# Slot loop of the fused Mamba scan and attention: placement of the carried-state copy and of the decay exponentials

A Trainium2 kernel in Tile, reviewed for correctness before it was run.

## The reference

~~~python
import numpy as np
import jax
import jax.numpy as jnp
def _softmax(x, axis=-1):
    return jax.nn.softmax(x, axis=axis)
def _gelu(x):
    return jax.nn.gelu(x, approximate=True)
def _silu(x):
    return jax.nn.silu(x)
def _sigmoid(x):
    return jax.nn.sigmoid(x)
def _layernorm(x, axis=-1, eps=1e-5):
    m = jnp.mean(x, axis=axis, keepdims=True)
    v = jnp.var(x, axis=axis, keepdims=True)
    return (x - m) / jnp.sqrt(v + eps)
def _scatter_add(tgt, idx, src, axis=0):
    return tgt.at[idx].add(src)
def _segment_sum(src, seg, n):
    return jax.ops.segment_sum(src, seg, n)
kernel_name = 'mk_conv_attn_hybrid_d2_conv_nchw128_12d5b2'
def setup_inputs(seed: int = 0):
    np.random.seed(seed)
    _w = jnp.asarray
    def _rec_inputs():
        import jax
        import jax.numpy as jnp
        _gk = jax.random.key(seed)
        x = -0.0005207 + 1.001 * jax.random.normal(jax.random.fold_in(_gk, 1), (4, 128, 64, 64), jnp.float32)
        return x
    x = _rec_inputs()
    def _L0_conv_setup():
        import jax, jax.numpy as jnp
        import numpy as np
        EPS = 1e-05
        def _ln(x, w, b):
            mu = x.mean(-1, keepdims=True)
            var = x.var(-1, keepdims=True)
            return (x - mu) / jnp.sqrt(var + EPS) * w + b
        def _mamba(xc, in_proj_w, conv1d_w, conv1d_b, x_proj_w, dt_proj_w, dt_proj_b, A_log, D_skip, out_proj_w):
            Bc, H, W, D = xc.shape
            L = H * W
            di = conv1d_b.shape[0]
            N = A_log.shape[1]
            R = dt_proj_w.shape[1]
            u = xc.reshape(Bc, L, D)
            xz = u @ in_proj_w.T
            xin, z = jnp.split(xz, 2, axis=-1)
            xin = jnp.transpose(xin, (0, 2, 1))
            xin = jnp.pad(xin, ((0, 0), (0, 0), (3, 0)))
            xin = jax.lax.conv_general_dilated(xin, conv1d_w[:, None, :], (1,), 'VALID', feature_group_count=di, dimension_numbers=('NCH', 'OIH', 'NCH'))
            xin = jax.nn.silu(xin + conv1d_b[None, :, None])
            xin = jnp.transpose(xin, (0, 2, 1))
            x_dbl = xin @ x_proj_w.T
            dt, Bm, Cm = jnp.split(x_dbl, [R, R + N], axis=-1)
            delta = jax.nn.softplus(dt @ dt_proj_w.T + dt_proj_b)
            A = -jnp.exp(A_log)
            dA = jnp.exp(delta[..., None] * A)
            dBu = delta[..., None] * Bm[:, :, None, :] * xin[..., None]
            def step(h, inp):
                dA_t, dBu_t, C_t = inp
                h = dA_t * h + dBu_t
                y = jnp.einsum('bdn,bn->bd', h, C_t)
                return (h, y)
            h0 = jnp.zeros((Bc, di, N), dA.dtype)
            _, ys = jax.lax.scan(step, h0, (jnp.transpose(dA, (1, 0, 2, 3)), jnp.transpose(dBu, (1, 0, 2, 3)), jnp.transpose(Cm, (1, 0, 2))))
            y = jnp.transpose(ys, (1, 0, 2)) + D_skip * xin
            out = y * jax.nn.silu(z) @ out_proj_w.T
            return out.reshape(Bc, H, W, D)
        key = jax.random.key(seed)
        ks = jax.random.split(key, 12)
        B, C, H, W = (4, 128, 64, 64)
        D = C // 4
        di, N, R = (2 * D, 16, 2)
        s = 0.05
        return {'x': jax.random.normal(ks[0], (B, C, H, W), jnp.float32), 'ln_w': jnp.ones((C,), jnp.float32), 'ln_b': jnp.zeros((C,), jnp.float32), 'lc_fc1_w': jax.random.normal(ks[1], (C, 1, 3, 3), jnp.float32) * s, 'lc_fc1_b': jnp.zeros((C,), jnp.float32), 'lc_ln_w': jnp.ones((C,), jnp.float32), 'lc_ln_b': jnp.zeros((C,), jnp.float32), 'lc_fc2_w': jax.random.normal(ks[2], (C, C), jnp.float32) * s, 'lc_fc2_b': jnp.zeros((C,), jnp.float32), 'in_proj_w': jax.random.normal(ks[3], (2 * di, D), jnp.float32) * s, 'conv1d_w': jax.random.normal(ks[4], (di, 4), jnp.float32) * s, 'conv1d_b': jnp.zeros((di,), jnp.float32), 'x_proj_w': jax.random.normal(ks[5], (R + 2 * N, di), jnp.float32) * s, 'dt_proj_w': jax.random.normal(ks[6], (di, R), jnp.float32) * s, 'dt_proj_b': jnp.zeros((di,), jnp.float32), 'A_log': jax.random.uniform(ks[7], (di, N), jnp.float32), 'D_skip': jnp.ones((di,), jnp.float32), 'out_proj_w': jax.random.normal(ks[8], (D, di), jnp.float32) * s, 'proj_w': jax.random.normal(ks[9], (C, C), jnp.float32) * s, 'proj_b': jnp.zeros((C,), jnp.float32), 'skip_scale': jnp.ones((1,), jnp.float32)}
    _L0_conv_all = _L0_conv_setup()
    _L0_conv_in = {k: v for k, v in _L0_conv_all.items() if k in ('ln_w', 'ln_b', 'lc_fc1_w', 'lc_fc1_b', 'lc_ln_w', 'lc_ln_b', 'lc_fc2_w', 'lc_fc2_b', 'in_proj_w', 'conv1d_w', 'conv1d_b', 'x_proj_w', 'dt_proj_w', 'dt_proj_b', 'A_log', 'D_skip', 'out_proj_w', 'proj_w', 'proj_b', 'skip_scale', )}
    del _L0_conv_all
    def _L1_attn_setup():
        import jax, jax.numpy as jnp
        import numpy as np
        E = 128
        H = 4
        D = E // H
        key = jax.random.key(seed)
        ks = jax.random.split(key, 5)
        b, n = (4, 4096)
        x = jax.random.normal(ks[0], (b, n, E), dtype=jnp.float32)
        W_qkv = jax.random.normal(ks[1], (E, 3 * E), dtype=jnp.float32) * (1.0 / np.sqrt(E))
        b_qkv = jax.random.normal(ks[2], (3 * E,), dtype=jnp.float32) * 0.01
        W_proj = jax.random.normal(ks[3], (E, E), dtype=jnp.float32) * (1.0 / np.sqrt(E))
        b_proj = jax.random.normal(ks[4], (E,), dtype=jnp.float32) * 0.01
        return {'x': x, 'W_qkv': W_qkv, 'b_qkv': b_qkv, 'W_proj': W_proj, 'b_proj': b_proj}
    _L1_attn_all = _L1_attn_setup()
    _L1_attn_in = {k: v for k, v in _L1_attn_all.items() if k in ('W_qkv', 'b_qkv', 'W_proj', 'b_proj', )}
    del _L1_attn_all
    def _L1_ffn_setup():
        import jax, jax.numpy as jnp
        import numpy as np
        B, N, D, C, E, K = (8, 8192, 128, 128, 8, 2)
        key = jax.random.key(seed)
        k0, k1, k2 = jax.random.split(key, 3)
        x = jax.random.normal(k0, (B, N, D), dtype=jnp.float32)
        router_w = jax.random.normal(k1, (D, E), dtype=jnp.float32) * 0.05
        router_b = jnp.zeros((E,), dtype=jnp.float32)
        expert_w = jax.random.normal(k2, (E, D, C), dtype=jnp.float32) * (1.0 / np.sqrt(D))
        expert_b = jnp.zeros((E, C), dtype=jnp.float32)
        return {'x': x, 'router_w': router_w, 'router_b': router_b, 'expert_w': expert_w, 'expert_b': expert_b}
    _L1_ffn_all = _L1_ffn_setup()
    _L1_ffn_in = {k: v for k, v in _L1_ffn_all.items() if k in ('router_w', 'router_b', 'expert_w', 'expert_b', )}
    del _L1_ffn_all
    return {
        "x": x,
        "L0_conv_ln_w": _L0_conv_in["ln_w"],
        "L0_conv_ln_b": _L0_conv_in["ln_b"],
        "L0_conv_lc_fc1_w": _L0_conv_in["lc_fc1_w"],
        "L0_conv_lc_fc1_b": _L0_conv_in["lc_fc1_b"],
        "L0_conv_lc_ln_w": _L0_conv_in["lc_ln_w"],
        "L0_conv_lc_ln_b": _L0_conv_in["lc_ln_b"],
        "L0_conv_lc_fc2_w": _L0_conv_in["lc_fc2_w"],
        "L0_conv_lc_fc2_b": _L0_conv_in["lc_fc2_b"],
        "L0_conv_in_proj_w": _L0_conv_in["in_proj_w"],
        "L0_conv_conv1d_w": _L0_conv_in["conv1d_w"],
        "L0_conv_conv1d_b": _L0_conv_in["conv1d_b"],
        "L0_conv_x_proj_w": _L0_conv_in["x_proj_w"],
        "L0_conv_dt_proj_w": _L0_conv_in["dt_proj_w"],
        "L0_conv_dt_proj_b": _L0_conv_in["dt_proj_b"],
        "L0_conv_A_log": _L0_conv_in["A_log"],
        "L0_conv_D_skip": _L0_conv_in["D_skip"],
        "L0_conv_out_proj_w": _L0_conv_in["out_proj_w"],
        "L0_conv_proj_w": _L0_conv_in["proj_w"],
        "L0_conv_proj_b": _L0_conv_in["proj_b"],
        "L0_conv_skip_scale": _L0_conv_in["skip_scale"],
        "L1_attn_W_qkv": _L1_attn_in["W_qkv"],
        "L1_attn_b_qkv": _L1_attn_in["b_qkv"],
        "L1_attn_W_proj": _L1_attn_in["W_proj"],
        "L1_attn_b_proj": _L1_attn_in["b_proj"],
        "L1_ffn_router_w": _L1_ffn_in["router_w"],
        "L1_ffn_router_b": _L1_ffn_in["router_b"],
        "L1_ffn_expert_w": _L1_ffn_in["expert_w"],
        "L1_ffn_expert_b": _L1_ffn_in["expert_b"],
    }
def reference(x, L0_conv_ln_w, L0_conv_ln_b, L0_conv_lc_fc1_w, L0_conv_lc_fc1_b, L0_conv_lc_ln_w, L0_conv_lc_ln_b, L0_conv_lc_fc2_w, L0_conv_lc_fc2_b, L0_conv_in_proj_w, L0_conv_conv1d_w, L0_conv_conv1d_b, L0_conv_x_proj_w, L0_conv_dt_proj_w, L0_conv_dt_proj_b, L0_conv_A_log, L0_conv_D_skip, L0_conv_out_proj_w, L0_conv_proj_w, L0_conv_proj_b, L0_conv_skip_scale, L1_attn_W_qkv, L1_attn_b_qkv, L1_attn_W_proj, L1_attn_b_proj, L1_ffn_router_w, L1_ffn_router_b, L1_ffn_expert_w, L1_ffn_expert_b):
    import jax
    import jax.numpy as jnp
    def _L0_conv_ref(x, ln_w, ln_b, lc_fc1_w, lc_fc1_b, lc_ln_w, lc_ln_b, lc_fc2_w, lc_fc2_b, in_proj_w, conv1d_w, conv1d_b, x_proj_w, dt_proj_w, dt_proj_b, A_log, D_skip, out_proj_w, proj_w, proj_b, skip_scale):
        import jax, jax.numpy as jnp
        import numpy as np
        EPS = 1e-05
        def _ln(x, w, b):
            mu = x.mean(-1, keepdims=True)
            var = x.var(-1, keepdims=True)
            return (x - mu) / jnp.sqrt(var + EPS) * w + b
        def _mamba(xc, in_proj_w, conv1d_w, conv1d_b, x_proj_w, dt_proj_w, dt_proj_b, A_log, D_skip, out_proj_w):
            Bc, H, W, D = xc.shape
            L = H * W
            di = conv1d_b.shape[0]
            N = A_log.shape[1]
            R = dt_proj_w.shape[1]
            u = xc.reshape(Bc, L, D)
            xz = u @ in_proj_w.T
            xin, z = jnp.split(xz, 2, axis=-1)
            xin = jnp.transpose(xin, (0, 2, 1))
            xin = jnp.pad(xin, ((0, 0), (0, 0), (3, 0)))
            xin = jax.lax.conv_general_dilated(xin, conv1d_w[:, None, :], (1,), 'VALID', feature_group_count=di, dimension_numbers=('NCH', 'OIH', 'NCH'))
            xin = jax.nn.silu(xin + conv1d_b[None, :, None])
            xin = jnp.transpose(xin, (0, 2, 1))
            x_dbl = xin @ x_proj_w.T
            dt, Bm, Cm = jnp.split(x_dbl, [R, R + N], axis=-1)
            delta = jax.nn.softplus(dt @ dt_proj_w.T + dt_proj_b)
            A = -jnp.exp(A_log)
            dA = jnp.exp(delta[..., None] * A)
            dBu = delta[..., None] * Bm[:, :, None, :] * xin[..., None]
            def step(h, inp):
                dA_t, dBu_t, C_t = inp
                h = dA_t * h + dBu_t
                y = jnp.einsum('bdn,bn->bd', h, C_t)
                return (h, y)
            h0 = jnp.zeros((Bc, di, N), dA.dtype)
            _, ys = jax.lax.scan(step, h0, (jnp.transpose(dA, (1, 0, 2, 3)), jnp.transpose(dBu, (1, 0, 2, 3)), jnp.transpose(Cm, (1, 0, 2))))
            y = jnp.transpose(ys, (1, 0, 2)) + D_skip * xin
            out = y * jax.nn.silu(z) @ out_proj_w.T
            return out.reshape(Bc, H, W, D)
        B, C, H, W = x.shape
        Dc = C // 4
        xp = jnp.transpose(x, (0, 2, 3, 1))
        xn = _ln(xp, ln_w, ln_b)
        inp = xn
        y = jnp.transpose(xn, (0, 3, 1, 2))
        h = jax.lax.conv_general_dilated(y, lc_fc1_w, (1, 1), 'SAME', feature_group_count=C, dimension_numbers=('NCHW', 'OIHW', 'NCHW'))
        h = h + lc_fc1_b[None, :, None, None]
        h = jnp.transpose(_ln(jnp.transpose(h, (0, 2, 3, 1)), lc_ln_w, lc_ln_b), (0, 3, 1, 2))
        h = jax.nn.gelu(h, approximate=False)
        h = jnp.einsum('bchw,oc->bohw', h, lc_fc2_w) + lc_fc2_b[None, :, None, None]
        y = y + h
        x_norm = _ln(jnp.transpose(y, (0, 2, 3, 1)), ln_w, ln_b)
        chunks = x_norm.reshape(B, H, W, 4, Dc)
        chunks = jnp.transpose(chunks, (3, 0, 1, 2, 4)).reshape(4 * B, H, W, Dc)
        m = _mamba(chunks, in_proj_w, conv1d_w, conv1d_b, x_proj_w, dt_proj_w, dt_proj_b, A_log, D_skip, out_proj_w) + skip_scale * chunks
        cat = jnp.transpose(m.reshape(4, B, H, W, Dc), (1, 2, 3, 0, 4)).reshape(B, H, W, C)
        out = _ln(inp + cat, ln_w, ln_b) @ proj_w.T + proj_b
        return jnp.transpose(out, (0, 3, 1, 2))
    def _L1_attn_ref(x, W_qkv, b_qkv, W_proj, b_proj):
        import jax, jax.numpy as jnp
        import numpy as np
        E = 128
        H = 4
        D = E // H
        b, n, e = x.shape
        qkv = (x @ W_qkv + b_qkv).reshape(b, n, H, D, 3)
        qkv = jnp.transpose(qkv, (4, 0, 2, 1, 3))
        q, k, v = (qkv[0], qkv[1], qkv[2])
        scale = 1.0 / np.float32(np.sqrt(e))
        scores = jnp.einsum('bhnd,bhmd->bhnm', q, k) * scale
        att = jax.nn.softmax(scores, axis=-1)
        out = jnp.einsum('bhnm,bhmd->bhnd', att, v)
        out = jnp.transpose(out, (0, 2, 1, 3)).reshape(b, n, e)
        return out @ W_proj + b_proj
    def _L1_ffn_ref(x, router_w, router_b, expert_w, expert_b):
        import jax, jax.numpy as jnp
        import numpy as np
        B, N, D, C, E, K = (8, 8192, 128, 128, 8, 2)
        router_probs = jax.nn.softmax(x @ router_w + router_b, axis=-1)
        top_p, top_i = jax.lax.top_k(router_probs, K)
        top_p = top_p / jnp.sum(top_p, axis=-1, keepdims=True)
        expert_out = jnp.einsum('bnd,edc->bnec', x, expert_w) + expert_b
        gathered = jnp.take_along_axis(expert_out, top_i[..., None], axis=2)
        return jnp.einsum('bnk,bnkc->bnc', top_p, gathered)
    def _gn(v, G=32, eps=1e-5):
        B_, C_, H_, W_ = v.shape
        g = v.reshape(B_, G, C_ // G, H_, W_)
        m = jnp.mean(g, axis=(2, 3, 4), keepdims=True)
        s = jnp.var(g, axis=(2, 3, 4), keepdims=True)
        return ((g - m) / jnp.sqrt(s + eps)).reshape(v.shape)
    def _ln_c(v, eps=1e-6):
        m = jnp.mean(v, axis=1, keepdims=True)
        s = jnp.var(v, axis=1, keepdims=True)
        return (v - m) / jnp.sqrt(s + eps)
    def _ln_t(v, eps=1e-5):
        m = jnp.mean(v, axis=-1, keepdims=True)
        s = jnp.var(v, axis=-1, keepdims=True)
        return (v - m) / jnp.sqrt(s + eps)
    def _to_tokens(v):
        B_, C_, H_, W_ = v.shape
        return v.reshape(B_, C_, H_ * W_).transpose(0, 2, 1)
    def _from_tokens(t, like):
        B_, C_, H_, W_ = like.shape
        return t.transpose(0, 2, 1).reshape(B_, C_, H_, W_)
    x = x + _L0_conv_ref(_gn(x), L0_conv_ln_w, L0_conv_ln_b, L0_conv_lc_fc1_w, L0_conv_lc_fc1_b, L0_conv_lc_ln_w, L0_conv_lc_ln_b, L0_conv_lc_fc2_w, L0_conv_lc_fc2_b, L0_conv_in_proj_w, L0_conv_conv1d_w, L0_conv_conv1d_b, L0_conv_x_proj_w, L0_conv_dt_proj_w, L0_conv_dt_proj_b, L0_conv_A_log, L0_conv_D_skip, L0_conv_out_proj_w, L0_conv_proj_w, L0_conv_proj_b, L0_conv_skip_scale)
    t = _to_tokens(x)
    t = t + _L1_attn_ref(_ln_t(t), L1_attn_W_qkv, L1_attn_b_qkv, L1_attn_W_proj, L1_attn_b_proj)
    t = t + _L1_ffn_ref(_ln_t(t), L1_ffn_router_w, L1_ffn_router_b, L1_ffn_expert_w, L1_ffn_expert_b)
    x = _from_tokens(t, x)
    return x
~~~

## The kernel before

This version passed the check below.

Parts that the change does not touch are left out, as marked.

~~~python
from collections import deque
from contextlib import ExitStack
import concourse.bass as bass
import concourse.tile as tile
from concourse import mybir
from concourse.masks import make_identity
from concourse._compat import with_exitstack
F32 = mybir.dt.float32
F32R = mybir.dt.float32r
I32 = mybir.dt.int32
AF = mybir.ActivationFunctionType
ALU = mybir.AluOpType
AX = mybir.AxisListType
PSUM = bass.MemoryType.PSUM
P = 128
C = 128
EPS = 1e-5
BLK = 512
NT = BLK // P
IMG = 64
DI = 64
NST = 16
DH = 32
NH = 4
NE = 8
ATT_SCALE = 1.0 / (128.0**0.5)
SCORE_MAX = 50.0
VALUE_MAX = 1e12
@with_exitstack
def conv_mamba_attn_moe_kernel(ctx: ExitStack, tc: tile.TileContext, t: dict):
    nc = tc.nc
    x, out = t["x"], t["out"]
    B, _, L = x.shape
    NB = L // BLK
    NTILE = L // P
    ROWS = BLK // IMG
    const = ctx.enter_context(tc.tile_pool(name="const", bufs=1))
    small = ctx.enter_context(tc.tile_pool(name="small", bufs=4))
    dram = ctx.enter_context(tc.tile_pool(name="dram", bufs=2, space=bass.MemoryType.DRAM))
    tsave = dram.tile([B, P, NTILE * C], F32, name="tsave", bufs=1)
    setup = ExitStack()
    scratch = setup.enter_context(tc.tile_pool(name="scratch", bufs=1))
    def load(name, shape=None, src=None, eng=nc.sync, pool=const):
        src = t[name] if src is None else src
        w = pool.tile(list(shape or src.shape), F32, name=f"w_{name}")
        eng.dma_start(out=w, in_=src)
        return w
    ident = const.tile([P, P], F32, name="ident")
    make_identity(nc, ident)
    ones = const.tile([1, P], F32, name="ones")
    nc.gpsimd.memset(ones, 1.0)
    mhalf = const.tile([P, NT], F32, name="mhalf")
    nc.gpsimd.memset(mhalf, -0.5)
    rev = const.tile([P, NE], F32, name="rev")
# ... lines 55 to 69 left out
    taps = const.tile([P, 9, P], F32, name="taps")
    for k in range(9):
        nc.vector.tensor_scalar_mul(taps[:, k, :], ident, fc1w[:, k : k + 1])
    inxc = const.tile([P, 2, P], F32, name="inxc")
# ... lines 74 to 76 left out
    amat = const.tile([P, NST], F32, name="amat")
    nc.scalar.activation(amat, alog, AF.Exp)
    nc.vector.tensor_scalar_mul(amat, amat, -1.0)
    wdt = const.tile([P, P], F32, name="wdt")
    crow = const.tile([P, C], F32, name="crow")
    general = const.tile([1, 1], I32, name="general")
    with (
        tc.tile_pool(name="bound", bufs=1) as bd,
        tc.tile_pool(name="ps_w", bufs=2, space=PSUM) as ps_w,
    ):
        pw = ps_w.tile([P, P], F32, name="pw")
        nc.tensor.matmul(pw, lhsT=xdt, rhs=dtT, start=True, stop=True)
        nc.vector.tensor_copy(wdt, pw)
        pw = ps_w.tile([P, P], F32, name="pw")
        nc.tensor.matmul(pw[0:1, :], lhsT=bvc, rhs=wp, start=True, stop=True)
        crow1 = bd.tile([1, C], F32, name="crow1")
        nc.vector.tensor_add(crow1, pw[0:1, :], bp)
        pw = ps_w.tile([P, P], F32, name="pw")
        nc.tensor.matmul(pw, lhsT=ones, rhs=crow1, start=True, stop=True)
        nc.vector.tensor_copy(crow, pw)
        sq = bd.tile([P, 2 * NH + 1], F32, name="sq")
        nc.vector.memset(sq, 0.0)
        bsq = bd.tile([DH, 2 * NH], F32, name="bsq")
        for i, (w, bias) in enumerate(((wqn, bqn), (wkn, bkn))):
            for h in range(NH):
                r = slice(DH * h, DH * h + DH)
                pw = ps_w.tile([P, P], F32, name="pw")
                nc.tensor.matmul(pw[0:DH, 0:DH], lhsT=w[:, r], rhs=w[:, r], start=True, stop=True)
                g = bd.tile([DH, DH], F32, name="g", bufs=2)
                nc.vector.tensor_copy(g, pw[0:DH, 0:DH])
                pw = ps_w.tile([P, P], F32, name="pw")
# ... lines 108 to 114 left out
        g = bd.tile([P, C], F32, name="gv")
        nc.vector.tensor_mul(g, wv, wv)
        nc.vector.tensor_reduce(sq[:, 2 * NH : 2 * NH + 1], g, AX.X, ALU.add)
        col1 = bd.tile([P, 1], F32, name="col1")
        nc.vector.memset(col1, 1.0)
        pw = ps_w.tile([P, P], F32, name="pw")
        nc.tensor.matmul(pw[0:1, 0 : 2 * NH + 1], lhsT=col1, rhs=sq, start=True, stop=True)
        norm = bd.tile([1, 2 * NH + 1], F32, name="norm")
        nc.vector.tensor_copy(norm, pw[0:1, 0 : 2 * NH + 1])
        pw = ps_w.tile([P, P], F32, name="pw")
        nc.tensor.matmul(pw[0:1, 0 : 2 * NH], lhsT=col1[0:DH, :], rhs=bsq, start=True, stop=True)
        bnorm = bd.tile([1, 2 * NH], F32, name="bnorm")
        nc.vector.tensor_copy(bnorm, pw[0:1, 0 : 2 * NH])
        power = bd.tile([1, 4 * NH], F32, name="power")
        nc.gpsimd.memset(power[:, 0 : 2 * NH], 0.125)
        nc.gpsimd.memset(power[:, 2 * NH :], 0.5)
        wn = bd.tile([1, 2 * NH], F32, name="wn")
        nc.gpsimd.tensor_tensor(wn, norm[:, 0 : 2 * NH], power[:, 0 : 2 * NH], ALU.pow)
        nc.gpsimd.tensor_tensor(bnorm, bnorm, power[:, 2 * NH :], ALU.pow)
        most = bd.tile([1, 2 * NH], F32, name="most")
        nc.vector.scalar_tensor_tensor(most, wn, 1.001 * float(C) ** 0.5, bnorm, ALU.mult, ALU.add)
        score = bd.tile([1, NH], F32, name="score")
        nc.vector.tensor_mul(score, most[:, 0:NH], most[:, NH:])
        fine = bd.tile([1, NH + 1], F32, name="fine")
# ... lines 139 to 142 left out
        ok = bd.tile([1, 1], F32, name="ok")
        nc.vector.tensor_reduce(ok, fine, AX.X, ALU.min)
        nc.vector.tensor_scalar(ok, ok, -1.0, 1.0, ALU.mult, ALU.add)
        nc.vector.tensor_copy(general, ok)
    setup.close()
    def any_scores(whole, tok):
        wq, wk, bq, bk, bv, bp = (load(k, pool=whole) for k in ("wq", "wk", "bq", "bk", "bv", "bp"))
        def normalised(src, psum):
            st = small.tile([P, NT, 6], F32, name="st")
            mv = small.tile([P, NT, 2], F32, name="mv")
# ... lines 153 to 156 left out
            rs = small.tile([P, NT], F32, name="rs")
            nc.gpsimd.tensor_scalar_add(rs, mv[:, :, 1], EPS)
            nc.gpsimd.tensor_tensor(rs, rs, mhalf, ALU.pow)
            xt = tok.tile([P, NT, C], F32, name="xt")
# ... lines 161 to 165 left out
        def transposed(src, psum):
            ps = psum.tile([P, BLK], F32, tag="work", name="ps_t")
# ... lines 168 to 170 left out
        def summed(ps, terms):
            for i, (lhsT, rhs) in enumerate(terms):
                nc.tensor.matmul(ps, lhsT=lhsT, rhs=rhs, start=i == 0, stop=i == len(terms) - 1)
        def experts(o, t_tok, xf, lg):
            if True:
                with (
                    tc.tile_pool(name="moe", bufs=2) as moe,
                    tc.tile_pool(name="ps_ex", bufs=2, space=PSUM) as ps_ex,
                    tc.tile_pool(name="ps_moe", bufs=2, space=PSUM) as psum,
                ):
                    wide = [P, NTILE, NE]
                    def routed(name, last=NE):
                        return moe.tile([P, NTILE, last], F32, name=name, bufs=1)
# ... lines 184 to 210 left out
                    for i in range(NB):
                        for j in range(NT):
                            k = NT * i + j
                            ex = ps_ex.tile([P, NE, C], F32, name="ex")
# ... lines 215 to 226 left out
                        ps = psum.tile([P, BLK], F32, tag="work", name="ps_p")
# ... lines 228 to 231 left out
                        prT = moe.tile([NE, BLK], F32, name="prT")
                        nc.scalar.copy(prT, ps[0:NE, :])
                        ps = psum.tile([P, BLK], F32, tag="work", name="ps_f")
                        nc.tensor.matmul(ps, lhsT=eb8, rhs=prT, start=True, stop=False)
# ... lines 236 to 240 left out
                        res = moe.tile([P, BLK], F32, name="res")
                        nc.scalar.copy(res, ps)
                        nc.sync.dma_start(out=o[:, i * BLK : (i + 1) * BLK], in_=res)
        def layer1_any(o, t_tok, xa):
            with ExitStack() as es:
                att = es.enter_context(tc.tile_pool(name="att", bufs=1))
                qT = [att.tile([P, L], F32, name=f"qT{hp}") for hp in range(2)]
                kT = [att.tile([P, L], F32, name=f"kT{hp}") for hp in range(2)]
                v = att.tile([P, NTILE, NH, 2 * DH], F32, name="v")
                nc.gpsimd.memset(v[:, :, :, DH:], 1.0)
                lg = att.tile([P, NTILE, NE], F32, name="lg")
                with tc.tile_pool(name="ps_qkv", bufs=4, space=PSUM) as psum:
                    for i in range(NB):
                        s = slice(i * BLK, (i + 1) * BLK)
                        for hp in range(2):
                            for dst, w, bias in ((qT, wq, bq), (kT, wk, bk)):
                                ps = psum.tile([P, BLK], F32, tag="work", name="ps_qk")
# ... lines 258 to 261 left out
                        ps = psum.tile([P, NT, NH, DH], F32, tag="work", name="ps_v")
# ... lines 263 to 268 left out
                xf = whole.tile([P, L], F32, tag="xcm", name="xf")
                with (
                    tc.tile_pool(name="sm", bufs=2) as sm,
                    tc.tile_pool(name="ps_sc", bufs=3, space=PSUM) as ps_sc,
                    tc.tile_pool(name="ps_av", bufs=1, space=PSUM) as ps_av,
                    tc.tile_pool(name="ps_att", bufs=1, space=PSUM) as psum,
                ):
                    def row_max(qb):
                        mx = sm.tile([P, NH, NT, NB], F32, name="mx")
                        for hp in range(2):
                            for j in range(NT):
                                k = NT * qb + j
                                for kb in range(NB):
                                    sc = ps_sc.tile([P, 2, BLK], F32, tag="sc", name="sc1")
# ... lines 283 to 293 left out
                        neg = sm.tile([P, NH, NT], F32, name="neg")
                        nc.vector.tensor_reduce(neg, mx, AX.X, ALU.max, negate=True)
                        for h in range(NH):
                            r = 64 * (h % 2) + DH
                            ps = psum.tile([P, BLK], F32, tag="work", name="ps_m")
# ... lines 299 to 306 left out
                    def attended(qb, sums):
                        s = slice(qb * BLK, (qb + 1) * BLK)
                        for hp in range(2):
                            av = ps_av.tile([P, BLK], F32, name="av")
                            for k in range(NTILE):
                                sc = ps_sc.tile([P, 2, BLK], F32, tag="sc", name="sc2")
# ... lines 313 to 318 left out
                                pT = sm.tile([P, 2, BLK], F32, name="pT")
# ... lines 320 to 326 left out
                            avs = sm.tile([P, BLK], F32, name=f"avs{hp}")
                            nc.scalar.copy(avs, av)
                            sums.append(avs)
                    def closed(qb, sums):
                        ao = tok.tile([P, NT, NH, DH], F32, name="ao", bufs=1)
                        for j in range(NT):
                            ps = psum.tile([P, NH, 2 * DH], F32, tag="work", name="ps_a")
# ... lines 334 to 338 left out
                            rden = small.tile([P, NH, 1], F32, name="rden")
# ... lines 340 to 343 left out
                        aT = sm.tile([P, BLK], F32, name="aT", bufs=1)
                        nc.scalar.copy(aT, transposed(ao.rearrange("p j h d -> p j (h d)"), psum))
                        ps = psum.tile([P, NT, C], F32, tag="work", name="ps_o")
                        for j in range(NT):
                            summed(ps[:, j, :], [(aT[:, j * P : (j + 1) * P], wp), (ones, bp)])
                        tt = t_tok[:, NT * qb : NT * (qb + 1), :]
                        nc.vector.tensor_add(tt, ps, tt)
                        nc.scalar.copy(xf[:, qb * BLK : (qb + 1) * BLK], normalised(tt, psum))
                        ps = psum.tile([P, NT, NE], F32, tag="work", name="ps_r")
                        for j in range(NT):
# ... lines 354 to 362 left out
                    for _ in row_max(0):
                        pass
                    for qb in range(NB):
                        ahead = row_max(qb + 1) if qb + 1 < NB else iter(())
                        sums = []
                        for _ in attended(qb, sums):
                            next(ahead, None)
                        for _ in ahead:
                            pass
                        closed(qb, sums)
# ... lines 373 to 375 left out
    def queued(ins):
        e = ins.ins.engine
        if e in last:
            tc.add_manual_dep(
# ... lines 380 to 396 left out
    def summed(ps, terms):
        for i, (lhsT, rhs) in enumerate(terms):
            mm(ps, lhsT, rhs, i == 0, i == len(terms) - 1)
    outgoing = []
    def send(out, in_, slots=1):
# ... lines 402 to 409 left out
    def pool(name, bufs=1, space=None):
        return main.enter_context(
            tc.tile_pool(name=name, bufs=bufs, **({} if space is None else {"space": space}))
# ... lines 413 to 416 left out
    def work(lane, shape=None):
        return ps_work.tile(shape or [P, BLK], F32, tag=f"work{lane}", name=f"ps_{lane}")
    def tmp(lane, name, shape=None):
        return side.tile(shape or [P, BLK], F32, tag=f"tmp{lane}", name=name, bufs=4)
# ... lines 421 to 427 left out
    def normalised(lane, src):
        st = small.tile([P, NT, 6], F32, name=f"st{lane}")
        mv = small.tile([P, NT, 2], F32, name=f"mv{lane}")
# ... lines 431 to 434 left out
        rs = small.tile([P, NT], F32, name=f"rs{lane}")
        vector.tensor_scalar_add(rs, mv[:, :, 1], EPS)
        shift = small.tile([P, NT], F32, name=f"shift{lane}")
# ... lines 438 to 452 left out
    IMAGE = "p (r w) -> p r w"
    def load_x(src, i, name):
        xs = side.tile([P, BLK], F32, tag="xs", name=name, bufs=4)
        sync.dma_start(out=xs, in_=src[:, i * BLK : (i + 1) * BLK])
        return xs
    def group_norm(b):
        gst = small.tile([P, NB, 6], F32, name="gst", bufs=1)
        ahead = [load_x(x[b], i, "xg") for i in range(2)]
        yield
        yield
        for i in range(0, NB, 2):
            now = ahead
            if i + 2 < NB:
                ahead = [load_x(x[b], i + 2 + u, "xg") for u in range(2)]
            yield
            for u in range(2):
                vector.bn_stats(out=gst[:, i + u, :], in_=now[u])
            yield
        gmv = small.tile([P, 2], F32, name="gmv", bufs=1)
# ... lines 472 to 475 left out
        gm = small.tile([P, 1], F32, name="gm", bufs=2)
        vector.tensor_copy(gm, ps[:, 0:1])
        gd = small.tile([P, 1], F32, name="gd", bufs=1)
        vector.tensor_sub(gd, gmv[:, 0:1], gm)
        gv = small.tile([P, 1], F32, name="gv", bufs=1)
# ... lines 481 to 485 left out
        gr = small.tile([P, 1], F32, name="gr", bufs=2)
# ... lines 487 to 490 left out
    def first_norm(b, i, lane):
# ... lines 492 to 503 left out
        y0 = mix.tile([P, ROWS + 2, IMG + 2], F32, name="y0", bufs=4)
# ... lines 505 to 508 left out
        if i == 0:
            gpsimd.memset(y0[:, 0, inner], 0.0)
        else:
            above = y0_of[b, i - 1]
            scalar.activation(
                above[:, ROWS + 1, inner], ps[:, 0, :], AF.Identity, bias=lnb, scale=lnw
            )
            gpsimd.tensor_copy(y0[:, 0, inner], above[:, ROWS, inner])
        if i == NB - 1:
            gpsimd.memset(y0[:, ROWS + 1, inner], 0.0)
        y0_of[b, i] = y0
# ... lines 520 to 522 left out
    def conv(b, i):
        cm = tmp("Y", "cm")
        h = work("Y") if b == 0 else cm
        hr = h.rearrange(IMAGE, w=IMG)
        def tap(k):
# ... lines 528 to 531 left out
            elif k == 0:
                vector.tensor_scalar(hr, y0, w, fc1b, ALU.mult, ALU.add)
            else:
                vector.scalar_tensor_tensor(hr, y0, w, hr, ALU.mult, ALU.add)
        for k in range(0, 9, 2):
# ... lines 537 to 568 left out
        xn = mix.tile([P, 3 + BLK], F32, name="xn", bufs=3)
        scalar.activation(xn[:, 3:], ps, AF.Identity, bias=lnb, scale=lnw)
        if i == 0:
            gpsimd.memset(xn[:, 0:3], 0.0)
        else:
            gpsimd.tensor_copy(xn[:, 0:3], xn_of[b, i - 1][:, BLK : BLK + 3])
        xn_of[b, i] = xn
        pairs = mix.tile([P, 2, 2 + BLK], F32, name="pairs")
# ... lines 577 to 586 left out
    def inputs(b, i, p):
# ... lines 588 to 598 left out
        xin = mix.tile([P, BLK], F32, name="xin", bufs=2)
        scalar.activation(xin, ps, AF.Silu, bias=cb)
        zs = mix.tile([P, BLK], F32, name="zs", bufs=4)
# ... lines 602 to 609 left out
        bc = tmp("Y", "bc")[0:DI, :]
        scalar.copy(bc, pb[0:DI, :])
        bcd = dram.tile([2, NST, 2 * BLK], F32, name="bcd", bufs=4)
        send(bcd.rearrange("c n (k q) -> (c n k) q", k=2), bc)
# ... lines 614 to 618 left out
        delta = mix.tile([P, BLK], F32, name="delta", bufs=2)
# ... lines 620 to 622 left out
        du = mix.tile([P, BLK], F32, name="du", bufs=2)
# ... lines 624 to 632 left out
    states = [mix.tile([P, 2, NST], F32, name=f"state{k}") for k in range(2)]
    def fetched(b, i, p, n):
        bcd = in_of[b, i, p][4]
        w = mix.tile([P, 2, BLK], F32, name="rows", bufs=4)
# ... lines 637 to 641 left out
    def decayed(b, i, p, n):
        da = mix.tile([P, BLK], F32, name="da", bufs=3)
        scalar.activation(da, in_of[b, i, p][2], AF.Exp, scale=amat[:, n : n + 1])
        return da
    def driven(b, i, p, n, w):
        du = in_of[b, i, p][3]
        h = mix.tile([P, BLK], F32, name="h", bufs=3)
        vector.tensor_mul(h, w[:, 0, :], du)
        return h
    def scan(b, i, p, n, w, da, h):
        vector.tensor_tensor_scan(
            out=h, data0=da, data1=h, initial=0.0 if i == 0 else states[b % 2][:, p, n : n + 1],
            op0=ALU.mult, op1=ALU.add,
        )
        hc = mix.tile([P, BLK], F32, name="hc", bufs=5)
        vector.tensor_mul(hc, w[:, 1, :], h)
        return hc
    def scanned(b, i, p, y):
# ... lines 660 to 662 left out
        gated[b, i, p] = zs
    def turned_on(y, term, first, last):
        for j in range(NT):
            s = slice(j * P, (j + 1) * P)
            tensor.matmul(
                y[:, s], lhsT=term[:, s], rhs=ident, start=first and j == 0,
                stop=last and j == NT - 1, is_transpose=True,
            )
    def summed_up(b, i, p, y):
# ... lines 672 to 675 left out
    def turned_back(b, i, p, yT):
        y = ps_y.tile([P, BLK], F32, name="y")
# ... lines 678 to 680 left out
    vst = side.tile([P, NH, NT, 2 * DH], F32, name="vst")
    gpsimd.memset(vst[:, :, :, DH:], 1.0)
    def closed(b, i):
        if i == 0:
            kqv[b] = [], [], [], dram.tile([P, NTILE * C], F32, name="td", bufs=3)
        kd, qd, vd, td = kqv[b]
        j, u = divmod(i, 2)
        if u == 0:
            kd.append(dram.tile([P, 2, 2 * BLK], F32, name=f"kd{j}"))
            qd.append(dram.tile([P, 2, 2, 2 * BLK], F32, name=f"qd{j}"))
            vd.append(dram.tile([NH, 2, P, NT * 2 * DH], F32, name=f"vd{j}"))
# ... lines 692 to 727 left out
        tt = side.tile([P, NT, C], F32, name="tt")
# ... lines 729 to 736 left out
        xa = tmp("X", "xa")
        scalar.copy(xa, ps)
        yield
        for d, w, bias in ((kd, wkn, bkn), (qd, wqn, bqn)):
# ... lines 741 to 743 left out
            hi = side.tile([P, BLK], F32R, name="hi", bufs=2)
            vector.tensor_scalar(hi, ps, bias, None, ALU.add)
            lo = side.tile([P, BLK], F32R, name="lo", bufs=2)
# ... lines 747 to 749 left out
            for half, w in enumerate((hi, lo)):
                w = w.bitcast(F32)
                if len(d.shape) == 4:
                    send(d[:, :, half, sj], w[:, None, :].to_broadcast([P, 2, BLK]))
                else:
                    send(d[:, half, sj], w)
            yield
# ... lines 757 to 763 left out
    STEP = 2
    def queries(b, qp, h):
        qs = att.tile([P, 2 * BLK], F32R, name="qs", bufs=2)
# ... lines 767 to 769 left out
    def keys(b, h, k, u, n):
        ks = att.tile([P, 2 * BLK], F32R, name="ks", bufs=3)
# ... lines 772 to 778 left out
    def values(b, h, k, u, n):
        v = att.tile([P, 2, NT, 2 * DH], F32, name="v", bufs=3)
# ... lines 781 to 785 left out
    RUNS = (
# ... lines 787 to 792 left out
    def attention(b):
        seen, parts = {}, []
        for q, lo, hi in RUNS:
# ... lines 796 to 798 left out
            for h in range(NH):
                for k0, k1 in zip(cuts, cuts[1:]):
                    parts.append((
                        q, h, k0 // 2, k0 % 2, k1 - k0, k0 == lo, k1 == hi, known > 0,
                        seen[q] == NB,
                    ))
        assert all(n == NB for n in seen.values())
        def load(part, qs=None):
            q, h, k, u, n = part[:5]
# ... lines 808 to 810 left out
        prev = None
        ahead = None
        for at, part in enumerate(parts):
            q, h, k, _, n, first, last, more, final = part
            if ahead is None:
                while not ready(b, part):
                    yield None
                ahead = load(part)
                for _ in range(2):
                    yield None
            qs, ks, v = ahead
            ahead = None
            for g in range(0, NT * n, STEP):
                if g == 0 and last:
                    prev = None
                    if more:
                        prev = att.tile([P, BLK], F32, name="prev", bufs=2)
                        sync.dma_start(out=prev, in_=partial.pop((b, q, h)))
                if g >= NT * n - 3 * STEP and ahead is None and at + 1 < len(parts):
                    nxt = parts[at + 1]
                    if ready(b, nxt):
                        ahead = load(nxt, qs if nxt[:2] == (q, h) and not nxt[5] else None)
                pTs = []
                for j in range(g, g + STEP):
                    sc = ps_sc.tile([P, 2, BLK], F32, name="sc")
# ... lines 836 to 840 left out
                    pT = att.tile([P, 2, BLK], F32, name="pT", bufs=4)
                    scalar.activation(pT, sc, AF.Exp, scale=ATT_SCALE)
                    pTs.append((v[:, j // NT, j % NT, :], pT))
                yield (
                    b, q, h, pTs, first and g == 0, last and g + STEP == NT * n, prev, final,
                )
    sums, partial, total, inverse, later = [None], {}, {}, {}, deque()
    def weighted(group):
        b, q, h, pTs, first, last, prev, final = group
        if first:
            sums[0] = ps_av.tile([P, BLK], F32, name="av")
        av = sums[0]
        for k, (v, pT) in enumerate(pTs):
            for u in range(2):
                mm(
                    av[64 * u : 64 * u + 2 * DH, :], v, pT[:, u, :],
                    first and k == 0, last and k == STEP - 1,
                )
        if last:
            avs = att.tile([P, BLK], F32, name="avs", bufs=2)
            scalar.copy(avs, av)
            if prev is not None:
                gpsimd.tensor_add(avs, avs, prev)
            if not final:
                partial[b, q, h] = dram.tile([P, BLK], F32, name=f"avd{q}{h}")
                send(partial[b, q, h], avs, 3)
                return
            if h == 0:
                total[b, q] = dram.tile([2, 2, NH, DH, BLK], F32, name=f"total{q}")
            d = total[b, q]
            send(d[:, :, h].rearrange("u k r q -> (u k) r q"), avs, 3)
            if h == NH - 1:
                work_left = inverted(b, q)
                later.extend((slot + n, work_left) for n in (4, 6, 8))
    def inverted(b, q):
        den = small.tile([P, 2 * NH * BLK // P], F32, name="den", bufs=1)
# ... lines 877 to 884 left out
        inverse[b, q] = d = dram.tile([2, NH, BLK], F32, name="inverse", bufs=4)
# ... lines 886 to 892 left out
    def finished(b, qb, lane):
# ... lines 894 to 896 left out
        acc = side.tile([P, NT, C], F32, name="acc", bufs=2)
# ... lines 898 to 916 left out
        xf = tmp(lane, "xf")
        scalar.copy(xf, ps)
        yield
        ps = work(lane, [P, NT, NE])
# ... lines 921 to 923 left out
        def routed(name, n=NE):
            return small.tile([P, NT, n], F32, name=f"{name}{lane}", bufs=1)
# ... lines 926 to 953 left out
        vector.tensor_mul(pr, pr, top1.to_broadcast(wide))
        yield
        ps = work(lane)
        for j in range(NT):
            tensor.transpose(ps[0:NE, j * P : (j + 1) * P], pr[:, j, :], ident)
        yield
        prT = tmp(lane, "prT")[0:NE, :]
        scalar.copy(prT, ps[0:NE, :])
        shares = dram.tile([NE, BLK], F32, name=f"shares{lane}")
        send(shares, prT)
        yield
        def share(e):
            if lane == "X":
                w = side.tile([P, 2, BLK], F32, name="share", bufs=3)
            else:
                w = mix.tile([P, 2, BLK], F32, tag="rows", name="share", bufs=4)
            sync.dma_start(
                out=w.rearrange("p k q -> p (k q)"),
                in_=shares[e : e + 2].rearrange("e q -> (e q)")[None].to_broadcast([P, 2 * BLK]),
            )
            return w
        ps = work(lane)
        mm(ps, eb8, prT, True, False)
        for j in range(NT):
            mm(ps[:, j * P : (j + 1) * P], acc[:, j, :], ident, False, j == NT - 1)
        yield
        res = tmp(lane, "res")
        scalar.copy(res, ps)
        yield
        ahead = deque(share(e) for e in (0, 2))
        yield
        yield
        for e in range(0, NE, 2):
            if e + 4 < NE:
                ahead.append(share(e + 4))
            yield
            w = ahead.popleft()
            if e:
                vector.tensor_add(res, res, ps)
            vector.tensor_mul(w, w, xf[:, None, :].to_broadcast([P, 2, BLK]))
            yield
            ps = work(lane)
            for u in range(2):
                mm(ps, ew[:, e + u, :], w[:, u, :], u == 0, u == 1)
        yield
        vector.tensor_add(res, res, ps)
        send(out[b][:, s], res, 2)
        yield
    lanes, done, running = {"X": deque(), "Y": deque()}, set(), {}
    inside = {"X": False, "Y": False}
    def advance(lane, second):
        if inside[lane] != second:
            return False
        while True:
            if lane not in running:
                tasks = lanes[lane] if lanes[lane] or slot < len(units) else lanes["X"]
                if not tasks or not all(k in done for k in tasks[0][2]):
                    return False
                if (
                    tasks[0][0][0] == "out" and slot < len(units) + 4
                    and not 2 <= slot % (2 * NST) < NST + 2
                ):
                    return False
                key, stages, _ = tasks.popleft()
                running[lane] = key, stages(lane) if callable(stages) else stages
            key, stages = running[lane]
            try:
                next(stages)
                inside[lane] = not second
                return True
            except StopIteration:
                assert not second
                done.add(key)
                del running[lane]
    def until(key):
        while key not in done:
            flush()
            count = len(done)
            moved = [
                advance(*half) for half in (("X", True), ("Y", False), ("Y", True), ("X", False))
            ]
            assert any(moved) or len(done) > count, key
    blocks = [(b, i) for b in range(B) for i in range(NB)]
    def before(k, n):
        return [("freed", *blocks[k - n])] if k >= n else []
    X, Y = lanes["X"], lanes["Y"]
    def upper(k):
        b, i = blocks[k]
        if i == 0:
            Y.append((("group", b), group_norm(b), []))
        if k != 1:
            Y.append((("y0", b, i), first_norm(b, i, "Y"), before(k, 4)))
    X.append((("y0", *blocks[1]), first_norm(*blocks[1], "X"), [("y0", *blocks[0])]))
    for k in range(-2, len(blocks)):
        if 0 <= k:
            b, i = blocks[k]
            Y.append((("in", b, i, 1), inputs(b, i, 1), [("scan", *blocks[k - 1], 1)] if k else []))
        if k + 2 < len(blocks):
            b, i = blocks[k + 2]
            if k + 2 == 0 or i > 0:
                upper(k + 2)
        if 0 <= k + 1 < len(blocks):
            b, i = blocks[k + 1]
            below = [("y0", b, i + 1)] if i < NB - 1 else []
            Y.append((("xn", b, i), conv(b, i), before(k + 1, 3) + below))
            Y.append((
                ("in", b, i, 0), inputs(b, i, 0),
                before(k + 1, 2) + ([("scan", *blocks[k], 0)] if k >= 0 else []),
            ))
        if 0 < k + 2 < len(blocks) and blocks[k + 2][1] == 0:
            upper(k + 2)
    left = [None]
    def attention_groups():
        for b in range(B):
            yield from attention(b)
        left.clear()
    groups = attention_groups()
    units = [(b, i, p, n) for b, i in blocks for p in range(2) for n in range(NST)]
    ALONE = NB // 2 * 2 * NST
    rows, decays, old, due, closing = {}, {}, None, deque(), deque()
    y_of, waiting, slot = {}, None, 0
    while slot < len(units) or due or closing or waiting or left or later or lanes["X"] or running:
        flush()
        for ahead in range(slot if slot == 0 else slot + 3, min(slot + 4, len(units))):
            until(("in", *units[ahead][:3]))
            rows[ahead] = fetched(*units[ahead])
        if old:
            (b, i, p, n), h = old
            if i < NB - 1:
                scalar.copy(states[b % 2][:, p, n : n + 1], h[:, BLK - 1 : BLK])
            old = None
        for ahead in range(slot if slot == 0 else slot + 2, min(slot + 3, len(units))):
            decays[ahead] = decayed(*units[ahead])
        unit = units[slot] if slot < len(units) else None
        if unit:
            w = rows.pop(slot)
            h = driven(*unit, w)
        advance("X", True)
        group = next(groups, None)
        if unit:
            hc = scan(*unit, w, decays.pop(slot), h)
            old = unit, h
            late = slot >= ALONE and unit[3] == 0
            due.append((slot + 1 + late, unit, hc, unit[3] == 0))
        advance("Y", False)
        while closing and closing[0][0] <= slot:
            turned_back(*closing.popleft()[1:])
        while due and due[0][0] <= slot:
            at, unit, term, first = due.popleft()
            b, i, p, n = unit
            if first:
                y_of[b, i, p] = ps_y.tile([P, BLK], F32, name="y")
            y, ends = y_of[b, i, p], n == NST - 1
            if at <= ALONE:
                mm(y, ident, term, first, ends)
                if ends:
                    summed_up(b, i, p, y_of.pop((b, i, p)))
            else:
                turned_on(y, term, first, ends)
                if ends:
                    yT = mix.tile([P, BLK], F32, name="yT")
                    scalar.copy(yT, y_of.pop((b, i, p)))
                    closing.append((slot + 1, b, i, p, yT))
        advance("Y", True)
        if waiting:
            weighted(waiting)
        waiting = group
        advance("X", False)
        while later and later[0][0] <= slot:
            next(later.popleft()[1])
        slot += 1
    while outgoing:
        flush()
    main.close()
    with tc.If(nc.values_load(general[0:1, 0:1]) > 0):
        again = ExitStack()
        whole = again.enter_context(tc.tile_pool(name="whole", bufs=1))
        tok = again.enter_context(tc.tile_pool(name="tok", bufs=2))
        layer1_any, anew = any_scores(whole, tok)
        with tc.For_i(0, B, 1) as b:
            t_tok = whole.tile([P, NTILE, C], F32, name="t_tok")
            xa = whole.tile([P, L], F32, tag="xcm", name="xa")
            nc.sync.dma_start(
                out=t_tok.rearrange("p k c -> p (k c)"),
                in_=tsave[bass.ds(b, 1)].rearrange("o p q -> (o p) q"),
            )
            with tc.tile_pool(name="ps_again", bufs=4, space=PSUM) as psum:
                for i in range(NB):
                    ps = anew(t_tok[:, NT * i : NT * (i + 1), :], psum)
                    nc.scalar.copy(xa[:, i * BLK : (i + 1) * BLK], ps)
            layer1_any(out[bass.ds(b, 1)].rearrange("o p q -> (o p) q"), t_tok, xa)
        again.close()
def _laid_out(i):
    import numpy as np
    f = {k: np.asarray(a) for k, a in i.items()}
    c0 = {k[len("L0_conv_") :]: a for k, a in f.items() if k.startswith("L0_conv_")}
    def col(a):
        return a.reshape(-1, 1)
    def row(a):
        return a.reshape(1, -1)
    def twice(a):
        return np.repeat(a, 2, axis=0)
    z = np.zeros((P, P), np.float32)
    inx, inz = z.copy(), z.copy()
    wout = np.zeros((P, 2, P), np.float32)
    wbc = np.zeros((P, 2, NST, 2), np.float32)
    xdt, dtT = np.zeros((4, P), np.float32), np.zeros((4, P), np.float32)
    for c in range(2):
        d = slice(c, P, 2)
        for p in range(2):
            s = slice(64 * p + 32 * c, 64 * p + 32 * c + 32)
            inx[s, d] = c0["in_proj_w"][:DI].T
            inz[s, d] = c0["in_proj_w"][DI:].T
            wout[d, p, s] = c0["out_proj_w"].T
        wbc[d, c] = c0["x_proj_w"][2:].reshape(2, NST, DI).transpose(2, 1, 0)
        xdt[2 * c : 2 * c + 2, d] = c0["x_proj_w"][:2]
        dtT[2 * c : 2 * c + 2, d] = c0["dt_proj_w"].T
    w = f["L1_attn_W_qkv"].reshape(C, NH, DH, 3)
    bw = f["L1_attn_b_qkv"].reshape(NH, DH, 3)
    wq, wk = np.zeros((C, 2, P), np.float32), np.zeros((C, 2, P), np.float32)
    bq, bk = np.zeros((P, 2), np.float32), np.zeros((P, 2), np.float32)
    for h in range(NH):
        s = slice(64 * (h % 2), 64 * (h % 2) + DH)
        wq[:, h // 2, s], wk[:, h // 2, s] = w[:, h, :, 0], w[:, h, :, 1]
        bq[s, h // 2], bk[s, h // 2] = bw[h, :, 0], bw[h, :, 1]
        bk[64 * (h % 2) + DH, h // 2] = 1.0
    x = f["x"]
    laid = {
        "x": x.reshape(x.shape[0], C, -1),
        "xtok": x.reshape(x.shape[0], C, -1, P).transpose(0, 3, 2, 1).reshape(x.shape[0], P, -1),
        "gmat": np.kron(np.eye(C // 4), np.full((4, 4), 0.25)).astype(np.float32),
        "lnw": col(c0["ln_w"]), "lnb": col(c0["ln_b"]),
        "lcw": col(c0["lc_ln_w"]), "lcb": col(c0["lc_ln_b"]),
        "fc1w": c0["lc_fc1_w"].reshape(C, 9), "fc1b": col(c0["lc_fc1_b"]),
        "fc2T": c0["lc_fc2_w"].T, "fc2b": col(c0["lc_fc2_b"]),
        "inx": inx, "inz": inz,
        "cw": twice(c0["conv1d_w"]).T,
        "cb": col(twice(c0["conv1d_b"])),
        "xdt": xdt, "dtT": dtT, "dtb": col(twice(c0["dt_proj_b"])),
        "wbc": wbc.reshape(P, -1), "alog": twice(c0["A_log"]),
        "dsk": col(twice(c0["D_skip"])), "wout": wout,
        "projT": c0["proj_w"].T, "projb": row(c0["proj_b"]), "skip": c0["skip_scale"],
        "wq": wq, "wk": wk, "wv": w[:, :, :, 2].reshape(C, C),
        "bq": bq, "bk": bk, "bv": row(bw[:, :, 2]),
        "wqn": w[:, :, :, 0].reshape(C, C), "wkn": w[:, :, :, 1].reshape(C, C),
        "bqn": col(bw[:, :, 0]), "bkn": col(bw[:, :, 1]), "bvc": col(bw[:, :, 2]),
        "wp": f["L1_attn_W_proj"], "bp": row(f["L1_attn_b_proj"]),
        "rw": f["L1_ffn_router_w"], "rb": f["L1_ffn_router_b"],
        "ew": f["L1_ffn_expert_w"].transpose(1, 0, 2), "eb8": f["L1_ffn_expert_b"],
    }
    return {k: np.ascontiguousarray(a) for k, a in laid.items()}
def kernel(**inputs):
    import concourse.bacc as bacc
    from concourse.bass_utils import run_bass_kernel_spmd
    laid = _laid_out(inputs)
    nc = bacc.Bacc("TRN2", target_bir_lowering=False, num_devices=1)
    t = {
        k: nc.dram_tensor(f"in_{k}", a.shape, mybir.dt.from_np(a.dtype), kind="ExternalInput").ap()
        for k, a in laid.items()
    }
    t["out"] = nc.dram_tensor("out", laid["x"].shape, F32, kind="ExternalOutput").ap()
    with tile.TileContext(nc) as tc:
        conv_mamba_attn_moe_kernel(tc, t)
    r = run_bass_kernel_spmd(nc, [{f"in_{k}": a for k, a in laid.items()}], core_ids=[0])
    return r.results[0]["out"].reshape(inputs["x"].shape)
~~~

## The change

The change rearranges one slot of the main software pipeline so that ScalarE meets its work in a better order. The column that carries a scan into the next block is now saved at the end of the slot that produced it, so the `old` variable that passed it to the next slot goes away. The decay for two slots ahead is issued after the attention exponentials of the slot instead of before the drive multiply. The arithmetic is meant to stay the same.

~~~diff
--- before.py
+++ after.py
@@ -1069,39 +1069,32 @@
         left.clear()
     groups = attention_groups()
     units = [(b, i, p, n) for b, i in blocks for p in range(2) for n in range(NST)]
     ALONE = NB // 2 * 2 * NST
-    rows, decays, old, due, closing = {}, {}, None, deque(), deque()
+    rows, decays, due, closing = {}, {}, deque(), deque()
     y_of, waiting, slot = {}, None, 0
     while slot < len(units) or due or closing or waiting or left or later or lanes["X"] or running:
         flush()
         for ahead in range(slot if slot == 0 else slot + 3, min(slot + 4, len(units))):
             until(("in", *units[ahead][:3]))
             rows[ahead] = fetched(*units[ahead])
-        if old:
-            (b, i, p, n), h = old
-            if i < NB - 1:
-                scalar.copy(states[b % 2][:, p, n : n + 1], h[:, BLK - 1 : BLK])
-            old = None
-        for ahead in range(slot if slot == 0 else slot + 2, min(slot + 3, len(units))):
-            decays[ahead] = decayed(*units[ahead])
         unit = units[slot] if slot < len(units) else None
         if unit:
             w = rows.pop(slot)
             h = driven(*unit, w)
         advance("X", True)
         group = next(groups, None)
+        for ahead in range(slot if slot == 0 else slot + 2, min(slot + 3, len(units))):
+            decays[ahead] = decayed(*units[ahead])
         if unit:
             hc = scan(*unit, w, decays.pop(slot), h)
-            old = unit, h
             late = slot >= ALONE and unit[3] == 0
             due.append((slot + 1 + late, unit, hc, unit[3] == 0))
         advance("Y", False)
         while closing and closing[0][0] <= slot:
             turned_back(*closing.popleft()[1:])
         while due and due[0][0] <= slot:
-            at, unit, term, first = due.popleft()
-            b, i, p, n = unit
+            at, (b, i, p, n), term, first = due.popleft()
             if first:
                 y_of[b, i, p] = ps_y.tile([P, BLK], F32, name="y")
             y, ends = y_of[b, i, p], n == NST - 1
             if at <= ALONE:
@@ -1114,8 +1107,11 @@
                     yT = mix.tile([P, BLK], F32, name="yT")
                     scalar.copy(yT, y_of.pop((b, i, p)))
                     closing.append((slot + 1, b, i, p, yT))
         advance("Y", True)
+        if unit and unit[1] < NB - 1:
+            b, i, p, n = unit
+            scalar.copy(states[b % 2][:, p, n : n + 1], h[:, BLK - 1 : BLK])
         if waiting:
             weighted(waiting)
         waiting = group
         advance("X", False)
~~~

## The check

The check is the build for the chip, then a run in the instruction-level simulator with its race detector on. The run must end, and the outputs must be finite and agree with the reference within bounds. The ways it can end:

A. it passes
B. a data race: two accesses to the same memory (SBUF, PSUM or DRAM) that nothing orders, a PSUM bank conflict among them
C. a semaphore race: a wait that different increments can meet, or an increment or clear that is not ordered with a wait and can change what the wait sees
D. deadlock or hang: instructions wait on each other for ever, whether the build finds the cycle, the simulator stops, or the run times out
E. NaN or inf turns up in an output or on the way
F. wrong values: finite, but they differ from the reference by more than the check allows
G. a read of memory that was never written or still holds another tile's data, or an access out of bounds
H. the build refuses the kernel: no space, an operand or instruction that the hardware rules do not allow, or a check of the builder such as low-precision accumulation
I. the chip stops the program with an error

## The review, before the run

Sizes: L = 4096 and BLK = 512, so NB = 8. There are 4·8·2·16 = 1024 units, and ALONE = 128.

**Names after the move (least trust).** The state copy now reads `unit` and `h` after the `due` loop.
- The old `due` loop ran `at, unit, term, first = due.popleft()`, which rebound `unit` to the previous slot's unit. Left alone, that would have paired this slot's `h` with unit n-1 and stored states in the wrong column.
- The new line `at, (b, i, p, n), term, first = due.popleft()` leaves `unit` alone, and the copy then takes `b, i, p, n = unit`.
- `h` is assigned in this loop only by `h = driven(*unit, w)`. The `h` names in `conv`, `weighted` and `attention` are locals.
- `w` and `group` are not rebound between assignment and use. `closing.append` uses the unpacked b, i, p, as before.
- `old` has no use left in the loop. When `slot >= 1024`, `unit` is None and the copy is skipped.

**states.** Unit (b, i, p, n) at slot s writes column (p, n). Its next reader is the scan of (b, i+1, p, n) at slot s+32.
- The copy now comes at the end of slot s instead of the start of s+1, so the write still precedes the read by about 31 slots.
- For i > 0, `scan` in slot s reads the same column as `initial` before the copy overwrites it. The copy reads `h`, which that scan writes, so the read comes first.
- Block 0 uses `initial=0.0`, so no unwritten column is read. The condition `unit[1] < NB - 1` matches the old `i < NB - 1`.

**h, 3 buffers.** `h` of slot s reuses the space of s-3. Outside block 7, the last reader is now the copy at the end of s-3, earlier than before. The scan is in place, and the multiply into `hc` only reads `h`, so column BLK-1 is the final state.

**da, 3 buffers.** At slot s the new tile is for s+2 and reuses the space of s-1, whose scan was issued a slot earlier. Tiles s, s+1 and s+2 are live together, which is exactly three. At slot 0 the range is 0..2, created before `decays.pop(0)`. For 1 ≤ s ≤ 1021 the loop adds s+2 once. At 1022 and 1023 the range is empty and the entries already exist.

**delta, 2 buffers.** `decayed` reads `in_of[...][2]`.
- The latest read for a (block, p) group is for n = 15, two slots before that unit's scan.
- The next user of that buffer is an `inputs` task that requires `("scan", ...)` of the group to be done. That cannot be marked before the group's last scan is summed.
- Only `advance("X", True)`, `driven` and `next(groups, None)` now come before the decay. `inputs` tasks are queued on Y, so none of these replaces delta.
- `until(("in", ...))` has already covered units through s+3.

**Engine order and deadlock.** `queued` adds dependencies that chain instructions on an engine. After the `until` calls, ScalarE's order becomes: X's second half, attention Exp, decay, Y with a possible `yT` copy between its two halves, state copy, possible `avs` copy, X's first half. The state copy waits for VectorE's scan of the same slot, which is earlier in the code. Every changed dependency, buffer releases included, still points backwards in code order, so no cycle forms. ScalarE may stall on the scan, which costs only time.

**Races and PSUM.** The moved instructions use only SBUF tiles tracked by Tile: `h`, `states`, `da`, delta and `amat`. The state copy and the `hc` multiply both only read `h`. No PSUM tile changes lifetime, accumulation flag or bank, and no semaphore is hand-written.

**Shapes and numerics.** Both operations keep their operands, dtypes and functions. No SBUF is added, and the values computed are the same.

Remaining doubt lies in the omitted bodies of `scanned`, `flush` and the engine wrappers. The change does not touch them, and they worked in the earlier version.

Chances: A 95%, B 1%, C 0.5%, D 1.5%, E 0.3%, F 1%, G 0.4%, H 0.2%, I 0.1%.

Forecast: A

## The result

The version passed the check.

## An earlier try

An earlier version of this change read memory that it had not written, or went out of bounds:

~~~text
RuntimeError: Attempt to read data for sbuf tensor state1_331 (id: 73) accessed memory that's potentially conflicting with
  - w_inx_141 (line 45, id: 38)
~~~

From that version to this one:

~~~diff
--- before.py
+++ after.py
@@ -1087,20 +1087,19 @@
             decays[ahead] = decayed(*units[ahead])
         if unit:
             hc = scan(*unit, w, decays.pop(slot), h)
             late = slot >= ALONE and unit[3] == 0
             due.append((slot + 1 + late, unit, hc, unit[3] == 0))
         advance("Y", False)
         while closing and closing[0][0] <= slot:
             turned_back(*closing.popleft()[1:])
         while due and due[0][0] <= slot:
-            at, unit, term, first = due.popleft()
-            b, i, p, n = unit
+            at, (b, i, p, n), term, first = due.popleft()
             if first:
                 y_of[b, i, p] = ps_y.tile([P, BLK], F32, name="y")
             y, ends = y_of[b, i, p], n == NST - 1
             if at <= ALONE:
                 mm(y, ident, term, first, ends)
                 if ends:
                     summed_up(b, i, p, y_of.pop((b, i, p)))
             else:
                 turned_on(y, term, first, ends)
~~~

## Which parts matter

Each of these was run through the same check:

- the change without its part at lines 1073 to 1073 (from `rows, decays, old, due, closing = {}, {}, None, deque(), deque()`) of the kernel before: passed the check

## Why

**The name that decides.** The moved copy reads `unit` and `h` after the `due` loop. In this version that loop unpacks `at, (b, i, p, n), term, first = due.popleft()`, so `unit` is still `units[slot]`, the unit whose scan filled `h`. `b, i, p, n = unit` then gives the column that belongs to that `h`.

**What the earlier try did.** Its only shown difference is `at, unit, term, first = due.popleft()` followed by `b, i, p, n = unit`. After any pop, `unit` named an older unit while `h` stayed current. The result can be counted out.

- Below ALONE = 128, slot 0 pops nothing and writes column (0, 0). Each slot s from 1 to 127 pops unit s-1 and writes its column with the state of unit s. Every column of `state0` is written, though with wrong contents.
- Batch 1 uses `state1` and starts at slot 256, where a term with n = 0 is due two slots later. Slot 256 pops unit 255, whose block is 7, so `unit[1] < NB - 1` is false and nothing is saved.
- Slot 257 pops nothing and writes column (0, 1). Slot 258 pops 256 and then 257, and writes (0, 1) again. Slot 259 pops 258 and writes (0, 2). Nothing writes (0, 0).
- Slot 288, the scan of (1, 1, 0, 0), is the first to read `state1`. It takes column (0, 0) as `initial`.

This matches the message: the read is of `state1`, not `state0`, and the bytes still counted as those of `w_inx`. The setup scratch pool was closed earlier by `setup.close()`. That `w_inx` lay in it is inferred, since its load is left out.

**State order in the passing version.** The scan of slot s reads its column before the end-of-slot copy replaces it, and the next reader is slot s+32. Column (0, 0) of `state1` is written at slot 256 and read at 288. A copy placed before the scan would have saved the product from `driven` rather than the state; not run.

**Decay.** At slot 0 the loop makes entries 0 to 2, and it must precede `decays.pop(slot)`. Placed after that line, slot 0 would find no entry 0; not run. From slot 1 to 1021 one entry is added per slot, two ahead. Three `da` buffers hold s, s+1 and s+2, and the reused space belonged to s-1, whose scan was issued a slot earlier.

**h.** `h` has three buffers. The new tile at slot s reuses s-3, whose last reader (the copy, or in block 7 the multiply into `hc`) now comes within s-3.

**`old`.** Restoring the line that also initialises `old` passed, so that part is inert once the uses of `old` are gone.

**Not settled.** No run isolates the move of the decay from the move of the copy. That the three buffers are tight is a count, not a test. Most of `scanned` and `queued`, and the body of `flush`, are left out, so the reasoning on `delta` and on engine order rests partly on the previous version passing. No timing is shown.

## On a chip

On a chip the order from the VectorE scan to the ScalarE copy rests on waits that the framework generates; the code as printed writes none by hand. The Trainium skill's VectorE page, "DVE Perf Modes", reports stale same-engine reads where no wait stands between writer and reader, so the scan and the multiply into `hc` need theirs too. Whether the new order saves any time is supported by nothing shown.

## The review in hindsight

The forecast was right, and the deciding step was the first: it saw that the old pop "rebound `unit` to the previous slot's unit" and that the new unpacking does not. The earlier try, which kept the old pop, confirms that this was the place that mattered.

One statement there was too narrow. It said the old pop would have "stored states in the wrong column". That holds for most slots, but the trips were not counted past ALONE. With `late`, a term with n = 0 is popped in the same slot as the next one and just before it, so `unit` ends as the next one and batch 1 leaves column (0, 0) of `state1` unwritten. The recorded failure was therefore a read of memory not written (G), not wrong values (F). The line `late = slot >= ALONE and unit[3] == 0`, read with `while due and due[0][0] <= slot:` and the index `states[b % 2]`, was enough to show it.

The checks on `da`, `h` and `states` agree with the pass, though no run tests them one by one.

## What to carry to other kernels

When a statement moves down a loop body, list every name it reads and look for a line in between that binds the name again; a loop that unpacks a queue entry into `unit` is such a line. If the wrong name selects a destination, count the trips to see which destinations are never written, including trips where the queue is popped twice or not at all. A mix-up of indices can first show as a read of unwritten memory, and only in a later batch.
